# A change to a kernel

A Trainium2 kernel in raw Bass. Each change is traced through the code before it is run; then its result is given, and at the end why.

## The inputs

From the reference program:

~~~python
kernel_name = 'mk_flamingo_gated_d2_seqx_r8_b98d10'
~~~

The reference program's inputs, by name, type and shape:

~~~text
x: float32 [32, 128, 128]
ctx_1024: float32 [32, 128, 128]
g_xattn: float32 [2]
g_ffn: float32 [2]
L0_xattn_Wq: float32 [128, 128]
L0_xattn_bq: float32 [128]
L0_xattn_Wk: float32 [128, 128]
L0_xattn_bk: float32 [128]
L0_xattn_Wv: float32 [128, 128]
L0_xattn_bv: float32 [128]
L0_xattn_Wo: float32 [128, 128]
L0_xattn_bo: float32 [128]
L0_ffn_ln_scale: float32 [128]
L0_ffn_ln_bias: float32 [128]
L0_ffn_attn_w: float32 [128, 128]
L0_ffn_attn_b: float32 [128]
L0_ffn_gate_w: float32 [8, 128]
L0_ffn_w1: float32 [8, 128, 512]
L0_ffn_b1: float32 [8, 512]
L0_ffn_w2: float32 [8, 512, 128]
L0_ffn_b2: float32 [8, 128]
L0_ffn_next_w: float32 [128, 128]
L0_ffn_next_b: float32 [128]
L1_xattn_Wq: float32 [128, 1024]
L1_xattn_Wk: float32 [128, 1024]
L1_xattn_Wv: float32 [128, 1024]
L1_xattn_Wo: float32 [1024, 128]
L1_xattn_bo: float32 [128]
L1_ffn_router_w: float32 [8, 128]
L1_ffn_gate_w: float32 [8, 352, 128]
L1_ffn_up_w: float32 [8, 352, 128]
L1_ffn_down_w: float32 [8, 128, 352]
~~~

## The kernel

This version passes the check below. Parts that the changes do not touch are left out, as marked.

~~~python
from contextlib import ExitStack
import numpy as np
import concourse.bass as bass
from concourse import mybir
ALU = mybir.AluOpType
ACT = mybir.ActivationFunctionType
# ... lines 7 to 12 stand in the diff
PAIRS = B // 2
H = 16
D0 = P // H
G = 32
HD1 = 64
E = 8
H0 = 4
I1 = 352
CHUNKS = ((0, 128), (128, 128), (256, 96))
EPS = 1e-5
# ... lines 23 to 28 stand in the diff
    for n, (lhsT, rhs) in enumerate(pairs):
        last = nc.tensor.matmul(out, lhsT, rhs, start=start and n == 0, stop=stop and n == len(pairs) - 1,
                                skip_group_check=True)
# ... lines 32 to 34 left out
def load_and_prepare(nc, ctx, A, k):
    def sb(name, shape, dt=F32):
        return ctx.enter_context(nc.sbuf_tensor(name, shape, dt))
    k.x_sb = sb("x_sb", [P, B + AHEAD, ROW])
# ... lines 39 to 41 left out
    k.ident = sb("ident", [P, P])
# ... lines 43 to 65 left out
    k.up_hi = sb("up_hi", [P, E, I1], F16)
# ... lines 67 to 74 stand in the diff
    with ExitStack() as tmp:
        def tb(name, shape, dt=F32):
            return tmp.enter_context(nc.sbuf_tensor(name, shape, dt))
        def sem(name):
            return tmp.enter_context(nc.semaphore(name))
        small = tb("small", [P, 6, P])
        big = tb("big", [P, 3, H * HD1])
# ... lines 82 to 88 stand in the diff
        gu = tb("gu", [P, 2, 3, E, P])
        down = k.cT[:, :, :, :].rearrange("p a b n -> p (a b n)").bitcast(F32)[:, 0:E * I1].rearrange("p (e i) -> p e i", e=E)
        banks = [tmp.enter_context(nc.psum_tensor(f"setup_bank{n}", [P, 512], F32)) for n in range(8)]
        small_landed, big_landed, gu_landed = sem("small_landed"), sem("big_landed"), sem("gu_landed")
        g_landed, tg_ready, zeroed, const_ready = sem("g_landed"), sem("tg_ready"), sem("zeroed"), sem("const_ready")
        moved_ready, evacuated = sem("moved_ready"), sem("evacuated")
        split_hi, numbered, centred = sem("split_hi"), sem("numbered"), sem("centred")
# ... lines 96 to 111 left out
        for c, (c0, rows) in enumerate(CHUNKS):
# ... lines 113 to 123 left out
        total = {}
        with nc.Block() as block:
            @block.sync
            def _(sp):
                def load(dst, src, landed):
                    sp.dma_start(dst, src).then_inc(landed, 16)
                    total[landed.name] = total.get(landed.name, 0) + 16
                def on_all(v):
                    return v.rearrange("(a n) -> a n", a=1).broadcast_to([P, v.shape[0]])
                load(k.gates[:, 0:2], on_all(A["g_xattn"]), g_landed)
                load(k.gates[:, 2:4], on_all(A["g_ffn"]), g_landed)
                for n, name in enumerate(("L0_xattn_Wq", "L0_xattn_Wk", "L0_xattn_Wv", "L0_xattn_Wo",
                                          "L0_ffn_attn_w", "L0_ffn_next_w")):
# ... lines 137 to 144 stand in the diff
                for n, name in enumerate(("L1_xattn_Wq", "L1_xattn_Wk", "L1_xattn_Wv")):
                    load(big[:, n, :], A[name], big_landed)
                load(wo1[:, :, :], A["L1_xattn_Wo"].rearrange("(j p) n -> p j n", p=P), big_landed)
                for w, name in enumerate(("L1_ffn_gate_w", "L1_ffn_up_w")):
                    for c, (c0, rows) in enumerate(CHUNKS):
                        load(gu[0:rows, w, c, :, :], A[name][:, c0:c0 + rows, :].rearrange("e i h -> i e h"), gu_landed)
                load(down, A["L1_ffn_down_w"].rearrange("e h i -> h e i"), gu_landed)
                def column(v):
# ... lines 153 to 168 left out
            @block.gpsimd
            def _(pool):
                nc.gpsimd.memset(k.ident[:, :], 0.0).then_inc(zeroed, 1)
                nc.gpsimd.memset(k.stack_sel[:, :, :, :, :], 0.0).then_inc(zeroed, 1)
# ... lines 173 to 180 stand in the diff
                nc.gpsimd.affine_select(out=k.ident[:, :], in_=k.ident[:, :], compare_op=ALU.not_equal, fill=1.0,
                                        base=0, pattern=[[-1, P]], channel_multiplier=1).then_inc(const_ready, 1)
                nc.gpsimd.affine_select(out=k.pick_head[:, :, :], in_=k.pick_head[:, :, :], compare_op=ALU.not_equal,
                                        fill=1.0, base=0, pattern=[[-1, H], [0, P]], channel_multiplier=1)\
                    .then_inc(const_ready, 1)
                for n, copies in enumerate((slice(0, 4, 2), slice(1, 4, 2), slice(0, 2), slice(2, 4))):
                    part = k.stack_sel[:, n, :, copies, :]
                    nc.gpsimd.affine_select(out=part, in_=part, compare_op=ALU.not_equal, fill=1.0, base=0,
                                            pattern=[[-D0, H], [0, 2], [-1, D0]], channel_multiplier=1)\
                        .then_inc(const_ready, 1)
            @block.scalar
            def _(act):
                act.wait_ge(g_landed, 32)
                nc.scalar.activation(k.tg[:, :], k.gates[:, :], ACT.Tanh).then_inc(tg_ready, 1)
# ... lines 195 to 258 left out
    R = 4
    with ExitStack() as ctx:
        def sb(name, shape, dt=F32):
            return ctx.enter_context(nc.sbuf_tensor("l0_" + name, shape, dt))
        def sem(name):
            return ctx.enter_context(nc.semaphore("l0_" + name))
        carrier = sb("carrier", [P, 3])
        taker = sb("taker", [P, 2])
# ... lines 267 to 270 left out
        bias_row = sb("bias_row", [P, P])
# ... lines 272 to 280 left out
        sums = sb("sums", [P, 4 * P])
# ... lines 282 to 293 left out
        def row(t, n):
            return t[:, bass.ds(n, 1), 0:P].rearrange("p a n -> p (a n)")
# ... lines 296 to 307 left out
                def statistics(n, w):
                    nc.vector.bn_stats(bn[:, w, :], row(k.x_sb, n)).then_inc(bn_done, 1)
                    alone(nc, dve, carrier, bn_done, n + 1)
                    nc.vector.bn_aggr(stats[:, w, :], bn[:, w, :]).then_inc(stats_ready, 1)
                def transposed_lo(n):
                    dve.wait_ge(T_hi_ready, 2 * n + 2)
                    nc.vector.tensor_tensor(T_lo[:, :], front_bank[:, 0:P], T_hi[:, :], ALU.subtract).then_inc(T_lo_ready, 1)
                    nc.vector.tensor_tensor(row(k.cT_lo, n), front_bank[:, P:2 * P], row(k.cT_hi, n), ALU.subtract).then_inc(T_lo_ready, 1)
# ... lines 316 to 328 left out
                def maxima(n, r):
                    dve.wait_ge(scored, R * n + r + 1)
                    nc.vector.tensor_reduce(neg_max[:, 4 * r:4 * r + 4], score_bank[r][:, :].rearrange("p (j n) -> p j n", j=4),
                                            AX.X, ALU.max, negate=True).then_inc(max_ready, 1)
                def maxima_out(n):
                    dve.wait_ge(maxT_moved, n + 1)
                    nc.vector.tensor_copy(neg_maxT[0:H, :], misc_bank[0:H, P:2 * P]).then_inc(maxT_ready, 1)
# ... lines 336 to 575 left out
        def sb(name, shape, dt=F32):
            return ctx.enter_context(nc.sbuf_tensor("f0_" + name, shape, dt))
        def sem(name):
            return ctx.enter_context(nc.semaphore("f0_" + name))
# ... lines 580 to 583 left out
        var = sb("var", [P, 2, 2])
# ... lines 585 to 597 left out
        def row(n):
            return k.x_sb[:, bass.ds(n, 1), 0:P].rearrange("p a n -> p (a n)")
# ... lines 600 to 733 left out
def second_attention(nc, k):
    Q = 4
    with ExitStack() as ctx:
        def sb(name, shape, dt=F32):
            return ctx.enter_context(nc.sbuf_tensor("l1_" + name, shape, dt))
# ... lines 739 to 745 stand in the diff
        xn = sb("xn", [P, 2, P])
        bias_row = sb("bias_row", [P, P])
# ... lines 748 to 752 left out
        neg_max = sb("neg_max", [P, H])
# ... lines 754 to 770 stand in the diff
            return t[:, bass.ds(n, 1), 0:P].rearrange("p a n -> p (a n)")
        with nc.Block() as block:
            @block.vector
            def _(dve):
# ... lines 775 to 779 left out
                nc.vector.tensor_scalar(bias_row[:, :], k.bo[:, 1, :], k.tg[:, 1:2], None, ALU.mult).then_inc(primed, 1)
                nc.vector.memset(taker[:, :], 0.0).then_inc(summed, 4)
                nc.vector.memset(acc[:, :, :], 0.0).then_inc(x_done, 2)
# ... lines 783 to 788 stand in the diff
                    nc.vector.bn_aggr(stats[:, w, :], bn[:, w, :]).then_inc(stats_ready, 1)
                def transposed_lo(n):
                    dve.wait_ge(T_hi_ready, n + 1)
                    nc.vector.tensor_tensor(T_lo[:, :], tz_bank[:, 0:P], T_hi[:, :], ALU.subtract).then_inc(T_lo_ready, 1)
                def y_lo(n, w, q):
# ... lines 794 to 797 left out
                def maxima(n, w, q):
                    dve.wait_ge(scored, Q * n + q + 1)
                    nc.vector.tensor_reduce(neg_max[:, Q * q:Q * q + Q], a_ring(w, q)[:, :].rearrange("p (h n) -> p h n", h=Q),
                                            AX.X, ALU.max, negate=True).then_inc(max_ready, 1)
                def maxima_out(n, w):
                    dve.wait_ge(maxT_moved, n + 1)
                    nc.vector.tensor_copy(neg_maxT[0:H, :], a_ring(w, Q)[0:H, 0:P]).then_inc(maxT_ready, 1)
                def sums(n, w, m):
                    O = pv_bank[m % 2][:, 0:2 * (P + 1)].rearrange("p (h n) -> p h n", h=2)
                    dve.wait_ge(pv_done, 8 * n + m + 1)
                    nc.vector.reciprocal(inv[:, 2 * m:2 * m + 2], O[:, :, P]).then_inc(inv_ready, 1)
# ... lines 809 to 815 stand in the diff
                            nc.vector.tensor_scalar(total, O[:, h, 0:P], inv[:, j:j + 1], None, ALU.mult).then_inc(summed, 1)
                            continue
                        if m:
# ... lines 819 to 824 stand in the diff
                for q in range(Q):
                    y_lo(0, 0, q)
# ... lines 827 to 848 stand in the diff
                pool.wait_ge(summed, 4)
# ... lines 850 to 867 stand in the diff
                nc.scalar.activation(carrier[:, 2:3], carrier[:, 0:1], ACT.Exp).then_inc(exp_done, 2)
                def transposed_hi(n):
                    act.wait_ge(T_moved, n + 1)
                    nc.scalar.activation(T_hi[:, :], tz_bank[:, 0:P], ACT.Copy).then_inc(T_hi_ready, 1)
# ... lines 872 to 895 left out
            def _(pe):
# ... lines 897 to 930 left out
                def transpose_maxima(n, w):
                    pe.wait_ge(max_ready, Q * n + Q)
                    nc.tensor.transpose(a_ring(w, Q)[0:H, 0:P], neg_max[:, :], k.ident[:, :]).then_inc(maxT_moved, 1)
                def score_by_key(n, w, q):
# ... lines 935 to 940 left out
                                         start=h == 0, stop=False, skip_group_check=True)
# ... lines 942 to 951 stand in the diff
                    last.then_inc(pv_done, 1)
                transpose(0, 0, wait=False)
                for q in range(Q):
                    project_x(0, 0, q, wait=False)
                    project_context(0, 0, q)
# ... lines 957 to 1121 stand in the diff
    with ExitStack() as ctx:
        def sb(name, shape, dt=F32):
            return ctx.enter_context(nc.sbuf_tensor("f1_" + name, shape, dt))
        def sem(name):
            return ctx.enter_context(nc.semaphore("f1_" + name))
        rows = sb("rows", [P, TILES + 2 * U, ROW])
# ... lines 1128 to 1130 left out
        var = sb("var", [P, U])
# ... lines 1132 to 1140 left out
        taker = sb("taker", [P, 2 + U])
        token = sb("token", [P, U], mybir.dt.uint32)
        t_bank, *bank = [ctx.enter_context(nc.psum_tensor(f"f1_bank{n}", [P, 512], F32)) for n in range(1 + 2 * U)]
# ... lines 1144 to 1146 left out
        (primed, landed, bn_done, stats_ready, var_ready, rstd_ready, hn_ready, T_moved, T_hi_ready, T_lo_ready, gate_done, up_done,
         silu_ready, hid_ready, hidT_moved, hidT_ready, down_done, token_ready, result_ready, result_free, stored) = map(sem, names)
        PIECES = ((P, slice(0, 2)), (CHUNKS[2][1], slice(2, 3)))
        def row(n):
            return rows[:, bass.ds(n, 1), 0:P].rearrange("p a n -> p (a n)")
        with nc.Block() as block:
# ... lines 1153 to 1170 stand in the diff
                    for v in range(U):
                        nc.vector.bn_aggr(stats[:, v, :], bn[:, v, :]).then_inc(stats_ready, 1)
                    dve.wait_ge(stats_ready, U * i + U)
                    nc.vector.tensor_scalar(var[:, :], stats[:, :, 1], EPS, None, ALU.add).then_inc(var_ready, 1)
                def normalised(i):
                    dve.wait_ge(rstd_ready, i + 1)
                    for v in range(U):
                        nc.vector.tensor_scalar(hn[:, v, :], row(U * i + v), stats[:, v, 0:1], rstd[:, v:v + 1],
                                                ALU.subtract, ALU.mult).then_inc(hn_ready, 1)
                def transposed_lo(i):
                    dve.wait_ge(T_hi_ready, i + 1)
                    nc.vector.tensor_tensor(T_lo[:, :], t_bank[:, 0:U * P], T_hi[:, :], ALU.subtract).then_inc(T_lo_ready, 1)
# ... lines 1183 to 1297 left out
def build(nc, A, out):
    with ExitStack() as ctx:
        k = Setup()
        load_and_prepare(nc, ctx, A, k)
# ... lines 1302 to 1308 stand in the diff
          'L0_ffn_w1', 'L0_ffn_b1', 'L0_ffn_w2', 'L0_ffn_b2', 'L0_ffn_next_w', 'L0_ffn_next_b', 'L1_xattn_Wq', 'L1_xattn_Wk',
# ... lines 1310 to 1323 left out
~~~

## The check

Each version is built for the chip and then run in the instruction-level simulator with its race detector on. The run must end, and the outputs must be finite and agree with the reference within bounds. A version can fail by a data race, a semaphore race, a deadlock, NaN or inf, wrong values, a read of memory that it has not written, or a refusal by the build. The simulator fills memory that was never written with NaN and refuses most reads of bytes that still belong to an earlier tile.

## Change 1, to the kernel above

~~~diff
--- before.py
+++ after.py
@@ -7,6 +7,7 @@
 F32 = mybir.dt.float32
 F16 = mybir.dt.float16
 BF16 = mybir.dt.bfloat16
+I32 = mybir.dt.int32
 AX = mybir.AxisListType
 P = 128
 B = 32
@@ -23,6 +24,9 @@
 TILES = B + E - 1
 AHEAD = 8
 TILES_STEP = 3
+LISTED = TILES + 2 * TILES_STEP
+REGION = B * P + P
+CONSTS = 3 + 3 * E + TILES_STEP
 ROW = P + 4
 def both_products(nc, out, pairs, start=True, stop=True):
     last = None
@@ -67,8 +71,10 @@
     k.up_lo = sb("up_lo", [P, E, I1], F16)
     k.downT = sb("downT", [P, 3, E, P])
     k.routerT = sb("routerT", [P, E])
-    k.tile_expert = sb("tile_expert", [1, TILES // TILES_STEP], mybir.dt.int32)
-    k.sorted_rows = nc.dram_tensor("sorted_rows", ((TILES + 6) * P, ROW), F32, kind="Internal").ap()
+    k.tile_expert = sb("tile_expert", [1, TILES // TILES_STEP], I32)
+    k.tile_row = sb("tile_row", [1, LISTED], I32)
+    k.empty_row = sb("empty_row", [P, ROW])
+    k.expert_rows = nc.dram_tensor("expert_rows", (E * REGION + (LISTED - B) * P, ROW), F32, kind="Internal").ap()
     k.rows_cleared = ctx.enter_context(nc.semaphore("rows_cleared"))
     k.x_landed = ctx.enter_context(nc.semaphore("x_landed"))
     k.ffn0_landed = ctx.enter_context(nc.semaphore("ffn0_landed"))
@@ -82,7 +88,6 @@
         bigT = tb("bigT", [P, 3, 8, P])
         wo1 = tb("wo1", [P, 8, P])
         numbers = tb("numbers", [P, B], mybir.dt.int32)
-        empty_row = tb("empty_row", [P, ROW])
         router = tb("router", [E, P])
         router_c = tb("router_c", [E, P])
         router_bn = tb("router_bn", [E, 8])
@@ -137,8 +142,8 @@
                     load(small[:, n, :], A[name], small_landed)
                 load(router[:, :], A["L1_ffn_router_w"], small_landed)
                 sp.wait_ge(zeroed, 9)
-                sp.dma_start(k.sorted_rows.rearrange("(j p) w -> p j w", p=P),
-                             empty_row[:, :].rearrange("p (a w) -> p a w", a=1).broadcast_to([P, TILES + 6, ROW])).then_inc(k.rows_cleared, 16)
+                sp.dma_start(k.expert_rows[E * REGION:, :].rearrange("(j p) w -> p j w", p=P),
+                             k.empty_row[:, :].rearrange("p (a w) -> p a w", a=1).broadcast_to([P, LISTED - B, ROW])).then_inc(k.rows_cleared, 16)
                 for b0 in range(0, B, 8):
                     load(k.x_sb[:, b0:b0 + 8, 0:P], A["x"][b0:b0 + 8].rearrange("b t d -> t b d"), k.x_landed)
                     load(k.ctx_sb[:, b0:b0 + 8, :], A["ctx_1024"][b0:b0 + 8].rearrange("b t d -> t b d"), k.x_landed)
@@ -173,8 +178,8 @@
                 nc.gpsimd.memset(k.pick_head[:, :, :], 0.0).then_inc(zeroed, 1)
                 nc.gpsimd.memset(k.x_sb[:, B:B + AHEAD, :], 0.0).then_inc(zeroed, 1)
                 nc.gpsimd.memset(k.x_sb[:, 0:B, P:ROW], 0.0).then_inc(zeroed, 1)
-                nc.gpsimd.memset(empty_row[:, 0:P], 0.0).then_inc(zeroed, 1)
-                nc.gpsimd.memset(empty_row[:, P:ROW], float(B * P)).then_inc(zeroed, 1)
+                nc.gpsimd.memset(k.empty_row[:, 0:P], 0.0).then_inc(zeroed, 1)
+                nc.gpsimd.memset(k.empty_row[:, P:ROW], float(B * P)).then_inc(zeroed, 1)
                 nc.gpsimd.iota(numbers[:, :], pattern=[[P, B]], base=0, channel_multiplier=1).then_inc(zeroed, 1)
                 nc.gpsimd.memset(k.ctx_sb[:, B:B + 3, :], 0.0).then_inc(zeroed, 1)
                 pool.wait_ge(zeroed, 9)
@@ -739,7 +744,7 @@
         def sem(name):
             return ctx.enter_context(nc.semaphore("l1_" + name))
         carrier = sb("carrier", [P, 3])
-        taker = sb("taker", [P, 2])
+        taker = sb("taker", [P, 8])
         bn = sb("bn", [P, 2, 6])
         stats = sb("stats", [P, 2, 2])
         work = sb("work", [P, 2, 4])
@@ -754,17 +759,50 @@
         neg_maxT = sb("neg_maxT", [P, P], BF16)
         probs = sb("probs", [P, H, P])
         inv = sb("inv", [P, H])
-        acc = sb("acc", [P, 2, P])
+        acc = sb("acc", [P, 2, ROW])
+        rows = sb("rows", [P, 2, ROW])
+        rowsT = sb("rowsT", [P, 2, P])
+        logits = sb("logits", [P, 2, E])
+        best = sb("best", [P, 2])
+        equal = sb("equal", [P, 2, E])
+        less8 = sb("less8", [P, E])
+        first = sb("first", [P, 2])
+        onehot = sb("onehot", [P, 2, E], BF16)
+        before = sb("before", [P, P], BF16)
+        ones = sb("ones", [P, P], BF16)
+        ranks = sb("ranks", [P, 3, E])
+        place = sb("place", [P, 2, E])
+        slot = sb("slot", [P, 2])
+        slot_i = sb("slot_i", [P, 2], mybir.dt.uint32)
+        region = sb("region", [P, E])
+        ends = sb("ends", [P, E])
+        tiles_i = sb("tiles_i", [1, E], I32)
+        tiles = sb("tiles", [1, E])
+        upto = sb("upto", [1, 2, 4 + E])
+        skip = sb("skip", [1, E])
+        tile_no_i = sb("tile_no_i", [1, LISTED, E], I32)
+        tile_no = sb("tile_no", [1, LISTED, E])
+        passed = sb("passed", [1, LISTED, E])
+        skipped = sb("skipped", [1, LISTED, E])
+        owner = sb("owner", [1, LISTED])
+        offset = sb("offset", [1, LISTED])
+        digit = sb("digit", [1, TILES_STEP])
+        digits = sb("digits", [1, LISTED // TILES_STEP, TILES_STEP])
+        code = sb("code", [1, LISTED // TILES_STEP])
+        ends_i = sb("ends_i", [1, E], I32)
         tz_bank, y_bank = (ctx.enter_context(nc.psum_tensor(f"l1_{name}", [P, 512], F32)) for name in ("tz", "y"))
         a_bank, b_bank, pv_bank = (
             [ctx.enter_context(nc.psum_tensor(f"l1_{name}{n}", [P, 512], F32)) for n in range(2)]
             for name in ("a", "b", "pv"))
         names = ("primed bn_done stats_ready norm_step xn_ready bias_added T_moved T_hi_ready T_lo_ready y_done Y_hi_ready "
                  "Y_lo_ready z_done Z_ready scored max_ready maxT_moved maxT_ready shifted exp_done pv_done inv_ready "
-                 "summed x_done").split()
+                 "summed x_done consts ones_ready rowsT_moved rowsT_ready routed chosen chose ranked placing slots_ready scattered "
+                 "tiling ends_ready filled").split()
         (primed, bn_done, stats_ready, norm_step, xn_ready, bias_added, T_moved, T_hi_ready, T_lo_ready, y_done, Y_hi_ready,
          Y_lo_ready, z_done, Z_ready, scored, max_ready, maxT_moved, maxT_ready, shifted, exp_done, pv_done, inv_ready,
-         summed, x_done) = map(sem, names)
+         summed, x_done, consts, ones_ready, rowsT_moved, rowsT_ready, routed, chosen, chose, ranked, placing, slots_ready, scattered,
+         tiling, ends_ready, filled) = map(sem, names)
+        SIDE = 2 * (P + 1)
         def a_ring(w, unit):
             return a_bank[(w * (Q + 1) + unit) % 2]
         def row(t, n):
@@ -783,6 +821,15 @@
                 dve.wait_ge(primed, 6)
                 dve.wait_ge(summed, 4)
                 dve.wait_ge(x_done, 2)
+                nc.vector.memset(ones[:, :], 1.0).then_inc(consts, 1)
+                nc.vector.memset(upto[:, :, 0:4], 0.0).then_inc(consts, 1)
+                for e in range(E):
+                    nc.vector.memset(less8[:, e:e + 1], float(e - E)).then_inc(consts, 1)
+                    nc.vector.memset(region[:, e:e + 1], float(e * REGION)).then_inc(consts, 1)
+                    nc.vector.memset(ends[:, e:e + 1], float(e * REGION)).then_inc(consts, 1)
+                for n in range(TILES_STEP):
+                    nc.vector.memset(digit[:, n:n + 1], float(E ** n)).then_inc(consts, 1)
+                dve.wait_ge(consts, CONSTS)
                 def statistics(n, w):
                     nc.vector.bn_stats(bn[:, w, :], row(k.x_sb, n)).then_inc(bn_done, 1)
                     alone(nc, dve, carrier, bn_done, n + 1)
@@ -809,7 +856,7 @@
                     if m == 0:
                         dve.wait_ge(bias_added, n + 1)
                     dve.wait_ge(inv_ready, 8 * n + m + 1)
-                    for h, total in enumerate((row(k.x_sb, n), acc[:, w, :])):
+                    for h, total in enumerate((row(k.x_sb, n), acc[:, w, 0:P])):
                         j = 2 * m + h
                         if m == 0 and h == 1:
                             dve.wait_ge(x_done, n + 1)
@@ -819,6 +866,45 @@
                             dve.wait_ge(summed, 16 * n + j + 3)
                         nc.vector.scalar_tensor_tensor(out=total, in0=O[:, h, 0:P], scalar=inv[:, j:j + 1], in1=total,
                                                        op0=ALU.mult, op1=ALU.add).then_inc(summed, 1)
+                def rows_transposed(j, v):
+                    dve.wait_ge(rowsT_moved, 2 * j + v + 1)
+                    nc.vector.tensor_copy(rowsT[:, v, :], pv_bank[v][:, SIDE:SIDE + P]).then_inc(rowsT_ready, 1)
+                def logits_out(j):
+                    dve.wait_ge(routed, j + 1)
+                    nc.vector.tensor_copy(logits[:, :, :].rearrange("p v e -> p (v e)"), pv_bank[0][:, SIDE:SIDE + 2 * E]).then_inc(chosen, 1)
+                def each(t):
+                    return t.rearrange("p (v a) -> p v a", a=1).broadcast_to([P, 2, E])
+                def both(t):
+                    return t.rearrange("p (a e) -> p a e", a=1).broadcast_to([P, 2, E])
+                def choose(j, part):
+                    dve.wait_ge(chosen, 4 * j + part + 1)
+                    if part == 0:
+                        nc.vector.tensor_reduce(best[:, :], logits[:, :, :], AX.X, ALU.max).then_inc(chosen, 1)
+                    elif part == 1:
+                        nc.vector.tensor_tensor(equal[:, :, :], logits[:, :, :], each(best[:, :]), ALU.is_equal).then_inc(chosen, 1)
+                    elif part == 2:
+                        nc.vector.tensor_tensor(equal[:, :, :], equal[:, :, :], both(less8[:, :]), ALU.mult).then_inc(chosen, 1)
+                def chosen_out(j, part):
+                    if part == 0:
+                        dve.wait_ge(chosen, 4 * j + 4)
+                        nc.vector.tensor_reduce(first[:, :], equal[:, :, :], AX.X, ALU.min).then_inc(chose, 1)
+                    else:
+                        dve.wait_ge(chose, 2 * j + 1)
+                        nc.vector.tensor_tensor(onehot[:, :, :], both(less8[:, :]), each(first[:, :]), ALU.is_equal).then_inc(chose, 1)
+                def ranks_out(j):
+                    dve.wait_ge(ranked, j + 1)
+                    nc.vector.tensor_copy(ranks[:, :, :].rearrange("p v e -> p (v e)"), pv_bank[0][:, SIDE:SIDE + 3 * E]).then_inc(placing, 1)
+                def put(j, part):
+                    dve.wait_ge(placing, 5 * j + part + 1)
+                    if part == 0:
+                        nc.vector.tensor_tensor(place[:, :, :], ranks[:, 0:2, :], both(ends[:, :]), ALU.add).then_inc(placing, 1)
+                    elif part == 1:
+                        nc.vector.tensor_tensor(place[:, :, :], place[:, :, :], onehot[:, :, :], ALU.mult).then_inc(placing, 1)
+                    elif part == 2:
+                        nc.vector.tensor_reduce(slot[:, :], place[:, :, :], AX.X, ALU.add).then_inc(placing, 1)
+                    elif part == 3:
+                        nc.vector.tensor_copy(slot_i[:, :], slot[:, :]).then_inc(slots_ready, 1)
+                        nc.vector.tensor_tensor(ends[:, :], ends[:, :], ranks[:, 2, :], ALU.add).then_inc(placing, 1)
                 statistics(0, 0)
                 statistics(1, 1)
                 transposed_lo(0)
@@ -827,22 +913,101 @@
                     maxima(0, 0, q)
                 maxima_out(0, 0)
                 transposed_lo(1)
-                with dve.Fori(0, PAIRS) as i:
+                def step(n, u, route=None):
+                    f, w, j = n + 1, 1 - u, route
+                    for q in range(Q):
+                        y_lo(f, w, q)
+                        if q:
+                            for h in range(2):
+                                if j is not None and u == 0:
+                                    if q == 1:
+                                        rows_transposed(j, h)
+                                    elif (q, h) == (2, 0):
+                                        logits_out(j)
+                                    elif q == 2:
+                                        choose(j, 0)
+                                    else:
+                                        choose(j, 1 + h)
+                                elif j is not None:
+                                    if (q, h) == (1, 0):
+                                        ranks_out(j)
+                                    elif q == 1:
+                                        put(j, 0)
+                                    elif q == 2:
+                                        put(j, 1 + h)
+                                    elif h == 0:
+                                        put(j, 3)
+                                sums(n, u, 2 * q - 2 + h)
+                        else:
+                            dve.wait_ge(xn_ready, n + 1)
+                            statistics(n + 2, u)
+                        maxima(f, w, q)
+                    transposed_lo(f + 1)
+                    maxima_out(f, w)
+                    if j is not None and u == 0:
+                        chosen_out(j, 0)
+                    sums(n, u, 2 * Q - 2)
+                    if j is not None and u == 0:
+                        chosen_out(j, 1)
+                    sums(n, u, 2 * Q - 1)
+                step(0, 0)
+                step(1, 1)
+                with dve.Fori(1, PAIRS) as i:
                     for u in range(2):
-                        n, f, w = 2 * i + u, 2 * i + u + 1, 1 - u
-                        for q in range(Q):
-                            y_lo(f, w, q)
-                            if q:
-                                sums(n, u, 2 * q - 2)
-                                sums(n, u, 2 * q - 1)
-                            else:
-                                dve.wait_ge(xn_ready, n + 1)
-                                statistics(n + 2, u)
-                            maxima(f, w, q)
-                        transposed_lo(f + 1)
-                        maxima_out(f, w)
-                        sums(n, u, 2 * Q - 2)
-                        sums(n, u, 2 * Q - 1)
+                        step(2 * i + u, u, i - 1)
+                j = PAIRS - 1
+                for v in range(2):
+                    rows_transposed(j, v)
+                logits_out(j)
+                for part in range(3):
+                    choose(j, part)
+                for part in range(2):
+                    chosen_out(j, part)
+                ranks_out(j)
+                for part in range(4):
+                    put(j, part)
+                done = [0]
+                def then(ins):
+                    done[0] += 1
+                    ins.then_inc(tiling, 1)
+                    dve.wait_ge(tiling, done[0])
+                dve.wait_ge(placing, 5 * PAIRS)
+                nc.vector.tensor_copy(ends_i[:, :], ends[0:1, :]).then_inc(ends_ready, 1)
+                then(nc.vector.scalar_tensor_tensor(out=tiles_i[:, :], in0=ends[0:1, :], scalar=float(P - 1), in1=region[0:1, :],
+                                                    op0=ALU.add, op1=ALU.subtract))
+                then(nc.vector.tensor_scalar(tiles_i[:, :], tiles_i[:, :], 7, None, ALU.arith_shift_right))
+                then(nc.vector.tensor_copy(tiles[:, :], tiles_i[:, :]))
+                nc.vector.tensor_copy(tile_no[:, :, :], tile_no_i[:, :, :]).then_inc(ends_ready, 1)
+                nc.vector.tensor_scalar(skip[:, :], tiles[:, :], float(-P), float(REGION), ALU.mult, ALU.add).then_inc(ends_ready, 1)
+                then(nc.vector.tensor_copy(upto[:, 0, 4:4 + E], tiles[:, :]))
+                for n in range(3):
+                    old, new, d = upto[:, n % 2], upto[:, 1 - n % 2], 2 ** n
+                    then(nc.vector.tensor_tensor(new[:, 4:4 + E], old[:, 4:4 + E], old[:, 4 - d:4 - d + E], ALU.add))
+                over_tiles = lambda t: t.rearrange("p (a e) -> p a e", a=1).broadcast_to([1, LISTED, E])
+                dve.wait_ge(ends_ready, 3)
+                then(nc.vector.tensor_tensor(passed[:, :, :], over_tiles(upto[:, 1, 4:4 + E]), tile_no[:, :, :], ALU.is_le))
+                nc.vector.tensor_tensor(skipped[:, :, :], passed[:, :, :], over_tiles(skip[:, :]), ALU.mult).then_inc(ends_ready, 1)
+                then(nc.vector.tensor_reduce(owner[:, :], passed[:, :, :], AX.X, ALU.add))
+                dve.wait_ge(ends_ready, 4)
+                nc.vector.tensor_reduce(offset[:, :], skipped[:, :, :], AX.X, ALU.add).then_inc(ends_ready, 1)
+                then(nc.vector.scalar_tensor_tensor(out=digits[:, :, :], in0=owner[:, :].rearrange("p (s n) -> p s n", n=TILES_STEP), scalar=float(E - 1),
+                                                    in1=digit[:, :].rearrange("p (a n) -> p a n", a=1).broadcast_to([1, LISTED // TILES_STEP, TILES_STEP]),
+                                                    op0=ALU.min, op1=ALU.mult))
+                dve.wait_ge(ends_ready, 5)
+                nc.vector.scalar_tensor_tensor(out=k.tile_row[:, :], in0=tile_no[:, :, 0], scalar=float(P), in1=offset[:, :],
+                                               op0=ALU.mult, op1=ALU.add).then_inc(ends_ready, 1)
+                then(nc.vector.tensor_reduce(code[:, :], digits[:, :, :], AX.X, ALU.add))
+                then(nc.vector.scalar_tensor_tensor(out=k.tile_expert[:, :], in0=code[:, 1:TILES // TILES_STEP + 1], scalar=float(E ** TILES_STEP),
+                                                    in1=code[:, 0:TILES // TILES_STEP], op0=ALU.mult, op1=ALU.add))
+                dve.wait_ge(ends_ready, 6)
+            @block.sync
+            def _(sp):
+                sp.wait_ge(ends_ready, 1)
+                _, rows_from = nc.values_load_multi_w_load_instructions(ends_i[:, :], [mybir.EngineType.SP], min_val=0,
+                                                                        max_val=(E - 1) * REGION + B * P)
+                for start in rows_from:
+                    sp.dma_start(k.expert_rows[bass.ds(start, P), :], k.empty_row[:, :]).then_inc(filled, 16)
+                sp.wait_ge(filled, 16 * E)
             @block.gpsimd
             def _(pool):
                 pool.wait_ge(primed, 6)
@@ -850,18 +1015,47 @@
                 def normal(n, w):
                     pool.wait_ge(stats_ready, n + 1)
                     normalise(nc, pool, stats[:, w, :], row(k.x_sb, n), xn[:, w, :], work[:, w, :], norm_step, 3 * n).then_inc(xn_ready, 1)
+                nc.gpsimd.memset(before[:, :], 1.0).then_inc(ones_ready, 1)
+                nc.gpsimd.iota(tile_no_i[:, :, :], pattern=[[1, LISTED], [0, E]], base=0, channel_multiplier=0).then_inc(consts, 1)
+                pool.wait_ge(ones_ready, 1)
+                nc.gpsimd.affine_select(out=before[:, :], in_=before[:, :], compare_op=ALU.is_gt, fill=0.0, base=0,
+                                        pattern=[[1, P]], channel_multiplier=-1).then_inc(ones_ready, 1)
+                def take(column, semaphore, value):
+                    pool.wait_ge(semaphore, value)
+                    nc.gpsimd.tensor_tensor(taker[:, column:column + 1], taker[:, 0:1], taker[:, 0:1], ALU.add)
+                def bias(n, column):
+                    take(column, xn_ready, n + 1)
+                    nc.gpsimd.tensor_tensor(row(k.x_sb, n), row(k.x_sb, n), bias_row[:, :], ALU.add).then_inc(bias_added, 1)
+                def scatter(j):
+                    take(1, slots_ready, j + 1)
+                    for v in range(2):
+                        nc.gpsimd.indirect_dma_start(k.expert_rows[:, :], bass.IndirectOffsetOnAxis(slot_i[:, v:v + 1], 0),
+                                                     rows[:, v, :], None).then_inc(scattered, 16)
+                def rows_out(n, u, j=None):
+                    if j is not None:
+                        take(2, scattered, 32 * j + 32)
+                    take(6 + u, summed, 16 * n + 20)
+                    nc.gpsimd.tensor_tensor(rows[:, u, :].rearrange("p (a n) -> p a n", a=1), k.x_sb[:, bass.ds(n, 1), :],
+                                            acc[:, u, :].rearrange("p (a n) -> p a n", a=1), ALU.add).then_inc(x_done, 1)
+                def pair(i, j=None):
+                    bias(2 * i, 4)
+                    pool.wait_ge(T_moved, 2 * i + 1)
+                    normal(2 * i + 2, 0)
+                    bias(2 * i + 1, 5)
+                    pool.wait_ge(T_moved, 2 * i + 2)
+                    normal(2 * i + 3, 1)
+                    if j is not None:
+                        scatter(j)
+                    rows_out(2 * i, 0, j)
+                    rows_out(2 * i + 1, 1)
                 normal(0, 0)
                 normal(1, 1)
-                with pool.Fori(0, PAIRS) as i:
-                    for u in range(2):
-                        n = 2 * i + u
-                        pool.wait_ge(xn_ready, n + 1)
-                        nc.gpsimd.tensor_tensor(row(k.x_sb, n), row(k.x_sb, n), bias_row[:, :], ALU.add).then_inc(bias_added, 1)
-                        pool.wait_ge(T_moved, n + 1)
-                        normal(n + 2, u)
-                        pool.wait_ge(summed, 16 * n + 20)
-                        nc.gpsimd.tensor_tensor(taker[:, 1:2], taker[:, 0:1], taker[:, 0:1], ALU.add)
-                        nc.gpsimd.tensor_tensor(row(k.x_sb, n), row(k.x_sb, n), acc[:, u, :], ALU.add).then_inc(x_done, 1)
+                pair(0)
+                pool.wait_ge(k.rows_cleared, 16)
+                with pool.Fori(1, PAIRS) as i:
+                    pair(i, i - 1)
+                scatter(PAIRS - 1)
+                pool.wait_ge(scattered, 16 * B)
             @block.scalar
             def _(act):
                 act.wait_ge(primed, 6)
@@ -942,10 +1136,30 @@
                     last = both_products(nc, out[:, :], [(row(c, n), y[:, w, Q * q:Q * q + Q, :].rearrange("p h n -> p (h n)"))
                                                          for c, y in ((k.cT_hi, Y_hi), (k.cT_hi, Y_lo), (k.cT_lo, Y_hi))], start=False)
                     last.then_inc(shifted, 1)
-                def weigh(n, w, m):
+                def route_transpose(j, v):
+                    pe.wait_ge(x_done, 2 * j + v + 3)
+                    nc.tensor.transpose(pv_bank[v][:, SIDE:SIDE + P], rows[:, v, 0:P], k.ident[:, :]).then_inc(rowsT_moved, 1)
+                def route_logits(j):
+                    pe.wait_ge(rowsT_ready, 2 * j + 2)
+                    for v in range(2):
+                        last = nc.tensor.matmul(pv_bank[0][:, SIDE + v * E:SIDE + v * E + E], rowsT[:, v, :], k.routerT[:, :], start=True, stop=True)
+                    last.then_inc(routed, 1)
+                def route_ranks(j):
+                    pe.wait_ge(chose, 2 * j + 2)
+                    for v, parts in enumerate(([(before, 0)], [(before, 1), (ones, 0)], [(ones, 0), (ones, 1)])):
+                        last = both_products(nc, pv_bank[0][:, SIDE + v * E:SIDE + v * E + E], [(t[:, :], onehot[:, u, :]) for t, u in parts])
+                    last.then_inc(ranked, 1)
+                def weigh(n, w, m, route=None):
                     if m % 2 == 0:
                         pe.wait_ge(exp_done, Q * n + m // 2 + 3)
                     pe.wait_ge(summed, 16 * n + 2 * m + 2)
+                    if route is not None:
+                        if w == 0 and m < 2:
+                            route_transpose(route, m)
+                        elif w == 0 and m == 2:
+                            route_logits(route)
+                        elif w == 1 and m == 0:
+                            route_ranks(route)
                     for h in range(2):
                         last = nc.tensor.matmul(pv_bank[m % 2][:, h * (P + 1):(h + 1) * (P + 1)], probs[:, 2 * m + h, :],
                                                 Z[:, w, 2 * m + h, :], start=True, stop=True)
@@ -957,165 +1171,34 @@
                     score_by_query(0, 0, q, wait=False)
                 transpose_maxima(0, 0)
                 transpose(1, 1)
-                with pe.Fori(0, PAIRS) as i:
+                def step(n, u, route=None):
+                    f, w = n + 1, 1 - u
+                    for q in range(Q):
+                        project_x(f, w, q)
+                        score_by_key(n, u, q)
+                        if q == 1:
+                            pe.wait_ge(Z_ready, Q * n + Q)
+                        if q:
+                            weigh(n, u, 2 * q - 2, route)
+                        project_context(f, w, q)
+                        if q:
+                            weigh(n, u, 2 * q - 1, route)
+                        score_by_query(f, w, q)
+                    transpose(f + 1, u)
+                    weigh(n, u, 2 * Q - 2)
+                    weigh(n, u, 2 * Q - 1)
+                    transpose_maxima(f, w)
+                step(0, 0)
+                step(1, 1)
+                pe.wait_ge(consts, CONSTS)
+                pe.wait_ge(ones_ready, 2)
+                with pe.Fori(1, PAIRS) as i:
                     for u in range(2):
-                        n, f, w = 2 * i + u, 2 * i + u + 1, 1 - u
-                        for q in range(Q):
-                            project_x(f, w, q)
-                            score_by_key(n, u, q)
-                            if q == 1:
-                                pe.wait_ge(Z_ready, Q * n + Q)
-                            if q:
-                                weigh(n, u, 2 * q - 2)
-                            project_context(f, w, q)
-                            if q:
-                                weigh(n, u, 2 * q - 1)
-                            score_by_query(f, w, q)
-                        transpose(f + 1, u)
-                        weigh(n, u, 2 * Q - 2)
-                        weigh(n, u, 2 * Q - 1)
-                        transpose_maxima(f, w)
-def route(nc, k):
-    N = 4
-    STEPS = B // N
-    BE = B * E
-    LISTED = TILES // TILES_STEP * 8
-    with ExitStack() as ctx:
-        def sb(name, shape, dt=F32):
-            return ctx.enter_context(nc.sbuf_tensor("r_" + name, shape, dt))
-        def sem(name):
-            return ctx.enter_context(nc.semaphore("r_" + name))
-        xs = sb("xs", [P, 2, N, P])
-        xT = sb("xT", [P, 2, N * P])
-        best = sb("best", [P, B])
-        equal = sb("equal", [P, B, E])
-        less8 = sb("less8", [P, E])
-        first = sb("first", [P, B])
-        onehot = sb("onehot", [P, B, E], BF16)
-        before = sb("before", [P, P], BF16)
-        ones = sb("ones", [P, P], BF16)
-        totals = sb("totals", [P, B, E])
-        runs = sb("runs", [P, 2, 16 + B, E])
-        tiles_i = sb("tiles_i", [P, E], mybir.dt.int32)
-        tiles = sb("tiles", [P, E])
-        ends = sb("ends", [P, 2, 4 + E])
-        place = sb("place", [P, B, E])
-        slot = sb("slot", [P, B])
-        slot_i = sb("slot_i", [P, B], mybir.dt.uint32)
-        tile_no = sb("tile_no", [1, LISTED, E])
-        tile_no_i = sb("tile_no_i", [1, LISTED, E], mybir.dt.int32)
-        passed = sb("passed", [1, LISTED, E])
-        digit = sb("digit", [1, 8])
-        packed = sb("packed", [1, LISTED // 8])
-        owner = sb("owner", [1, LISTED])
-        bank = [ctx.enter_context(nc.psum_tensor(f"r_bank{n}", [P, 512], F32)) for n in range(5)]
-        names = "primed ones_ready copied T_moved xT_ready routed chose ranked step slots_ready scattered".split()
-        primed, ones_ready, copied, T_moved, xT_ready, routed, chose, ranked, step, slots_ready, scattered = map(sem, names)
-        with nc.Block() as block:
-            @block.scalar
-            def _(act):
-                with act.Fori(0, STEPS // 2) as i:
-                    for w in range(2):
-                        act.wait_ge(T_moved, 2 * i + w + 1)
-                        nc.scalar.activation(xs[:, w, :, :], k.x_sb[:, bass.ds(2 * N * i + N * w, N), 0:P], ACT.Copy).then_inc(copied, 1)
-            @block.tensor
-            def _(pe):
-                pe.wait_ge(primed, 18)
-                logits = bank[4][:, 0:BE]
-                with pe.Fori(0, STEPS // 2) as i:
-                    for w in range(2):
-                        pe.wait_ge(copied, 2 * i + w + 1)
-                        pe.wait_ge(xT_ready, 2 * i + w + 1)
-                        for u in range(N):
-                            last = nc.tensor.transpose(bank[w][:, u * P:u * P + P], xs[:, w, u, :], k.ident[:, :])
-                        last.then_inc(T_moved, 1)
-                    for w in range(2):
-                        pe.wait_ge(xT_ready, 2 * i + w + 3)
-                        for u in range(N):
-                            last = nc.tensor.matmul(bank[4][:, bass.ds((2 * N * i + N * w + u) * E, E)], xT[:, w, u * P:u * P + P],
-                                                    k.routerT[:, :], start=True, stop=True)
-                        last.then_inc(routed, 1)
-                pe.wait_ge(chose, 1)
-                pe.wait_ge(ones_ready, 2)
-                oh = onehot[:, :, :].rearrange("p b e -> p (b e)")
-                nc.tensor.matmul(bank[2][:, 0:BE], before[:, :], oh, start=True, stop=True).then_inc(ranked, 1)
-                nc.tensor.matmul(bank[3][:, 0:BE], ones[:, :], oh, start=True, stop=True).then_inc(ranked, 1)
-            @block.gpsimd
-            def _(pool):
-                nc.gpsimd.memset(before[:, :], 1.0).then_inc(ones_ready, 1)
-                nc.gpsimd.iota(tile_no_i[:, :, :].rearrange("p (s n) e -> p s n e", n=8), pattern=[[TILES_STEP, TILES // TILES_STEP], [1, 8], [0, E]], base=0, channel_multiplier=0).then_inc(primed, 1)
-                pool.wait_ge(ones_ready, 1)
-                nc.gpsimd.affine_select(out=before[:, :], in_=before[:, :], compare_op=ALU.is_gt, fill=0.0, base=0,
-                                        pattern=[[1, P]], channel_multiplier=-1).then_inc(ones_ready, 1)
-                pool.wait_ge(slots_ready, 1)
-                pool.wait_ge(k.rows_cleared, 16)
-                for b in range(B):
-                    nc.gpsimd.indirect_dma_start(k.sorted_rows[:, :], bass.IndirectOffsetOnAxis(slot_i[:, b:b + 1], 0),
-                                                 k.x_sb[:, b, :], None).then_inc(scattered, 16)
-                pool.wait_ge(scattered, 16 * B)
-            @block.vector
-            def _(dve):
-                nc.vector.memset(ones[:, :], 1.0).then_inc(primed, 1)
-                for n in range(8):
-                    nc.vector.memset(digit[:, n:n + 1], float(E ** n) if n < 2 * TILES_STEP else 0.0).then_inc(primed, 1)
-                for e in range(E):
-                    nc.vector.memset(less8[:, e:e + 1], float(e - E)).then_inc(primed, 1)
-                nc.vector.memset(runs[:, :, 0:16, :], 0.0).then_inc(T_moved, 1)
-                nc.vector.memset(ends[:, :, 0:4], 0.0).then_inc(T_moved, 1)
-                nc.vector.memset(first[:, 0:1], 0.0).then_inc(xT_ready, 2)
-                with dve.Fori(0, STEPS // 2) as i:
-                    for w in range(2):
-                        dve.wait_ge(T_moved, 2 * i + w + 3)
-                        nc.vector.tensor_copy(xT[:, w, :], bank[w][:, :]).then_inc(xT_ready, 1)
-                steps = [0]
-                def then(ins):
-                    steps[0] += 1
-                    ins.then_inc(step, 1)
-                    dve.wait_ge(step, steps[0])
-                def over(t, axis):
-                    return t.rearrange("p (a e) -> p a e", a=1).broadcast_to([P, B, E]) if axis == 1 else \
-                        t.rearrange("p (b a) -> p b a", a=1).broadcast_to([P, B, E])
-                dve.wait_ge(routed, STEPS)
-                dve.wait_ge(primed, 18)
-                logits = bank[4][:, 0:BE].rearrange("p (b e) -> p b e", b=B)
-                then(nc.vector.tensor_reduce(best[:, :], logits, AX.X, ALU.max))
-                then(nc.vector.tensor_tensor(equal[:, :, :], logits, over(best[:, :], 2), ALU.is_equal))
-                then(nc.vector.tensor_tensor(place[:, :, :], equal[:, :, :], over(less8[:, :], 1), ALU.mult))
-                then(nc.vector.tensor_reduce(first[:, :], place[:, :, :], AX.X, ALU.min))
-                nc.vector.tensor_tensor(onehot[:, :, :], over(less8[:, :], 1), over(first[:, :], 2), ALU.is_equal).then_inc(chose, 1)
-                dve.wait_ge(ranked, 2)
-                dve.wait_ge(chose, 1)
-                nc.vector.tensor_copy(totals[:, :, :], bank[3][:, 0:BE].rearrange("p (b e) -> p b e", b=B)).then_inc(chose, 1)
-                then(nc.vector.tensor_copy(runs[:, 0, 16:16 + B, :], bank[3][:, 0:BE].rearrange("p (b e) -> p b e", b=B)))
-                for n in range(5):
-                    old, new, d = runs[:, n % 2], runs[:, 1 - n % 2], 2 ** n
-                    then(nc.vector.tensor_tensor(new[:, 16:16 + B, :], old[:, 16:16 + B, :], old[:, 16 - d:16 - d + B, :], ALU.add))
-                run = runs[:, 1]
-                then(nc.vector.tensor_scalar(tiles_i[:, :], run[:, 16 + B - 1, :], float(P - 1), None, ALU.add))
-                then(nc.vector.tensor_scalar(tiles_i[:, :], tiles_i[:, :], 7, None, ALU.arith_shift_right))
-                then(nc.vector.tensor_copy(tiles[:, :], tiles_i[:, :]))
-                then(nc.vector.tensor_copy(ends[:, 0, 4:4 + E], tiles[:, :]))
-                for n in range(3):
-                    old, new, d = ends[:, n % 2], ends[:, 1 - n % 2], 2 ** n
-                    then(nc.vector.tensor_tensor(new[:, 4:4 + E], old[:, 4:4 + E], old[:, 4 - d:4 - d + E], ALU.add))
-                end = ends[:, 1, 4:4 + E]
-                then(nc.vector.tensor_tensor(tiles[:, :], end, tiles[:, :], ALU.subtract))
-                then(nc.vector.tensor_scalar(tiles[:, :], tiles[:, :], float(P), None, ALU.mult))
-                then(nc.vector.tensor_tensor(totals[:, :, :], run[:, 16:16 + B, :], totals[:, :, :], ALU.subtract))
-                then(nc.vector.tensor_tensor(place[:, :, :], totals[:, :, :], over(tiles[:, :], 1), ALU.add))
-                then(nc.vector.tensor_tensor(place[:, :, :], bank[2][:, 0:BE].rearrange("p (b e) -> p b e", b=B), place[:, :, :], ALU.add))
-                then(nc.vector.tensor_tensor(place[:, :, :], place[:, :, :], onehot[:, :, :], ALU.mult))
-                then(nc.vector.tensor_reduce(slot[:, :], place[:, :, :], AX.X, ALU.add))
-                nc.vector.tensor_copy(slot_i[:, :], slot[:, :]).then_inc(slots_ready, 1)
-                then(nc.vector.tensor_copy(tile_no[:, :, :], tile_no_i[:, :, :]))
-                ends_all = end[0:1, :].rearrange("p (a e) -> p a e", a=1).broadcast_to([1, LISTED, E])
-                then(nc.vector.tensor_tensor(passed[:, :, :], ends_all, tile_no[:, :, :], ALU.is_le))
-                then(nc.vector.tensor_reduce(owner[:, :], passed[:, :, :], AX.X, ALU.add))
-                then(nc.vector.tensor_scalar(owner[:, :], owner[:, :], float(E - 1), None, ALU.min))
-                by_step = owner[:, :].rearrange("p (s n) -> p s n", n=8)
-                then(nc.vector.tensor_tensor(by_step, by_step, digit[:, :].rearrange("p (a n) -> p a n", a=1).broadcast_to([1, LISTED // 8, 8]), ALU.mult))
-                then(nc.vector.tensor_reduce(packed[:, :], by_step, AX.X, ALU.add))
-                then(nc.vector.tensor_copy(k.tile_expert[:, :], packed[:, :]))
+                        step(2 * i + u, u, i - 1)
+                for v in range(2):
+                    route_transpose(PAIRS - 1, v)
+                route_logits(PAIRS - 1)
+                route_ranks(PAIRS - 1)
 def second_ffn(nc, k, out):
     U = TILES_STEP
     STEPS = TILES // U
@@ -1153,18 +1236,21 @@
             @block.sync
             def _(sp):
                 with sp.Fori(0, STEPS + 2) as i:
-                    sp.wait_ge(landed, 16 * (i + 1))
-                    sp.dma_start(rows[:, bass.ts(i, U), :],
-                                 k.sorted_rows[bass.ts(i, U * P), :].rearrange("(j p) w -> p j w", p=P)).then_inc(landed, 16)
+                    _, starts = nc.values_load_multi_w_load_instructions(k.tile_row[0:1, bass.ts(i, U)], [mybir.EngineType.SP], min_val=0,
+                                                                         max_val=E * REGION + (LISTED - B - 1) * P)
+                    sp.wait_ge(landed, 16 * U * (i + 1))
+                    for v in range(U):
+                        sp.dma_start(rows[:, bass.ds(U * i + v, 1), :].rearrange("p a w -> p (a w)"),
+                                     k.expert_rows[bass.ds(starts[v], P), :]).then_inc(landed, 16)
             @block.vector
             def _(dve):
                 nc.vector.memset(carrier[:, 0:2], 0.0).then_inc(primed, 1)
-                nc.vector.memset(var[:, :], 1.0).then_inc(landed, 16)
+                nc.vector.memset(var[:, :], 1.0).then_inc(landed, 16 * U)
                 nc.vector.memset(half[:, :], -0.5).then_inc(result_ready, U)
                 dve.wait_ge(primed, 1)
-                dve.wait_ge(landed, 16)
+                dve.wait_ge(landed, 16 * U)
                 def statistics(i):
-                    dve.wait_ge(landed, 16 * (i + 2))
+                    dve.wait_ge(landed, 16 * U * (i + 2))
                     for v in range(U):
                         nc.vector.bn_stats(bn[:, v, :], row(U * i + v)).then_inc(bn_done, 1)
                     alone(nc, dve, carrier, bn_done, U * i + U)
@@ -1302,7 +1388,6 @@
         first_attention(nc, k)
         first_ffn(nc, k)
         second_attention(nc, k)
-        route(nc, k)
         second_ffn(nc, k, out.rearrange("b t d -> (b t) d"))
 _NAMES = ['x', 'ctx_1024', 'g_xattn', 'g_ffn', 'L0_xattn_Wq', 'L0_xattn_bq', 'L0_xattn_Wk', 'L0_xattn_bk', 'L0_xattn_Wv',
           'L0_xattn_bv', 'L0_xattn_Wo', 'L0_xattn_bo', 'L0_ffn_ln_scale', 'L0_ffn_ln_bias', 'L0_ffn_attn_w', 'L0_ffn_attn_b',
~~~

### Trace

1. Hunks in order.
- Constants: LISTED = 39+6 = 45, REGION = 4224, CONSTS = 3+24+3 = 30.
- Setup: `k.tile_row` is new, `k.empty_row` becomes persistent, and `k.expert_rows` (8·4224 + 13·128 = 35456 rows) replaces `sorted_rows`. The clearing DMA covers only rows from 33792.
- `second_attention`: `taker` widens to 8 and `acc` to ROW. About 30 small tiles and 14 semaphores are added. SIDE = 258 in the `pv` banks.
- DVE: constants, routing helpers, `step`, two peeled steps, loop 1..15, tail, tile tables.
- SP: a new block fills eight region ends.
- Pool: `before`, `tile_no_i`, scatter, `rows_out`, `pair`.
- PE: `route_transpose`, `route_logits`, `route_ranks` inside `weigh`.
- `route` is removed. `second_ffn` loads three tiles per step from `tile_row`.

2. Constants. Does `consts` reach 30? DVE gives ones 1, upto 1, 3·8 = 24 and digits 3, which is 29; the Pool `iota` gives 1. The total is 30, and both DVE and PE wait for the full total, so the mixed incrementers leave no ambiguity. `ones_ready` reaches 2 before PE reads `before`.

3. Row addressing. A tile t owned by expert e, with T tiles before e, gets 128t + Σ(4224 − 128·tiles) = 4224e + 128(t−T). Past the last tile it gets 33792 + 128(t−total). The total is at least 32 and t at most 44, so the last offset is 12·128, inside the 13 cleared tiles. `max_val` is the same number. Could a partial last tile be unwritten? SP fills 128 rows from `ends`. For count 4096 this ends at exactly 4224, so it stays in the region, and it never meets a scattered row.

4. Tables. `upto` goes 0→1→0→1 and is read at index 1. Its zero pads are 4 wide and the largest shift is 4. `code` has 15 entries; slices 1:14 and 0:13 give the 13 values of `tile_expert`, at most 511·512+511, exact in fp32. Each RAW inside the tail has `then` or an `ends_ready` wait: `passed` waits 3, `offset` 4, `tile_row` 5, end 6. SP waits for 1, which is the `ends_i` copy, issued first on DVE.

5. Pool and DVE counts. `x_done` starts at 2, and `rows_out(n)` makes it n+3. `route_transpose(j,v)` waits 2j+v+3, which is row 2j+v. For j=0 these are 3 and 4; for j=15 they are 33 and 34, and the last is 31+3 = 34. Is `acc[:,u]` free? `sums(n)` waits `x_done` n+1, which is `rows_out(n−2)`. Its four pad columns come from the whole-tile memset, so they are written.

6. Can `scatter(j)` before `rows_out(2i)` stall the loop? At i=1 scatter(0) needs `slots_ready` 1, which DVE gives in step(3), q=3. That step needs `x_done` 4, reached in pair(0), and bias 3, issued before the scatter. Rows 4 and 5 are normalised before it as well. No cycle is found. For i=15 the dependencies are the same, and scatter(15) comes after the loop, with DVE's straight tail feeding it.

7. Reuse of `rows` and `slot_i`. `rows_out(2i,0,j)` waits `scattered` 32j+32, the full count of both DMAs, and `summed` 16n+20. The latter follows DVE's copies of the transposes, hence PE's reads. Routing of j+1 begins only after that `rows_out`, so `put(j+1,3)` cannot overwrite `slot_i` under the earlier scatter. `chosen` gains 4 per j, `placing` 5 and `chose` 2, as the waits say.

8. PSUM flags. SIDE+128 = 386 fits the bank. A `start=True` clears bits over the whole bank, but `weigh` has single-product groups, and `route_ranks` issues each accumulation group back to back. No open group loses its bits.

9. PSUM sharing in time. Before the PE write to the side, `pe.wait_ge(summed, 16 * n + 2 * m + 2)` shows DVE done with bank m%2 for m−2. What holds PE's next write while DVE reads the side? Take j=0, n=2, m=0. `route_transpose(0,0)` writes `pv_bank[0][:, 258:386]` and increments `rowsT_moved` to 1. PE then issues at once the two `weigh` matmuls into `pv_bank[0][:, 0:258]`. DVE runs `dve.wait_ge(rowsT_moved, 2 * j + v + 1)`, then the `tensor_copy` from `pv_bank[0][:, SIDE:SIDE + P]`. There is no `pv_done` wait before that copy; the wait sits in `sums`, later.

10. Is there an indirect order? PE between the transpose and the matmuls has no wait, and `rowsT_ready` is asked only at m=2. So the DVE read and the PE write of one bank, on all four quadrants, are unordered. The bytes are disjoint. The Trainium skill's PSUM page says that such a pair collides even at disjoint columns, and that guarding must be by bank and quadrant.

11. The same at m=2: `route_logits` increments `routed`, then `weigh(2,0,2)` writes bank 0 at once. DVE at (q,h) = (2,0) has done `y_lo` and is likely waiting on `routed`, so `logits_out` reads bank 0 during those matmuls. In step(3), `ranks_out` against `weigh(3,1,0)` is alike. For every i from 1 to 15 the pattern repeats. In the tail it does not occur: no `weigh` follows, and `route_logits` and `route_ranks` wait on DVE results.

12. Does the visible code elsewhere keep banks apart? `transposed_lo` in the first attention waits `T_hi_ready` 2n+2, both ACT reads, before its first read of `front_bank`. `weigh` alternates two banks with a wait on the reader. This fits bank-wide exclusion, though whole-bank byte ordering would allow much of it too.

13. `second_ffn` and space. `landed` starts at 48 and gains 48 per step; SP waits 48(i+1), DVE 48(i+2), and 15 steps read 45 entries. The growth of about 10 KiB per partition in `second_attention` cannot be totalled, since much is left out. GpSimd touches no PSUM, and the new operands are in SBUF or read PSUM on DVE.

14. Weighing. Arithmetic, counts, addresses and reuse close. What remains open is PE writing a `pv` bank while DVE copies the side of that bank, first at step 2 and likely on an ordinary schedule. The forecast is a bank conflict; the doubt is whether the detector objects to disjoint bytes of one bank.

Verdict before the run: it fails with a data race (chance of passing: 41 in 100).

### Result

The version failed with a data race.

~~~text
PsumBankConflict: PSUM bank conflict (core 0): DVE READ(l1_pv0) and the earlier PE WRITE(l1_pv0) both use PSUM bank 6, partitions 0-31, and nothing orders them: the earlier instruction is PE instruction #3962 and engine DVE is only synchronized with PE instructions through #3960.
Prior Instruction I-4732 :  PE Matmult out=[dt.float32@l1_pv0_set+129:[[512, 128], [1, 129]]] in=[dt.float32@l1_Z_set+129:[[4128, 128], [1, 129]], dt.float32@l1_probs_set+128:[[2048, 128], [1, 128]]] start_tensor_calc=True stop_tensor_calc=True tile_size=(128, 128) tile_position=(0, 0)  update:S[l1_pv_done]++1
Current Instruction I-3394 : DVE TensorCopy wait:S[l1_rowsT_moved]>=R[DVE_tmp_3391] out=[dt.float32@l1_rowsT_set:[[256, 128], [1, 128]]] in=[dt.float32@l1_pv0_set+258:[[512, 128], [1, 128]]]  update:S[l1_rowsT_ready]++1
~~~

## Trying a fix

Steps 9 to 11 found it: DVE's rowsT copy of l1_pv0 is ordered through PE #3960, not #3962, the weigh matmul at +129. Side reads need pv_done first. Conversely, the tail's route_transpose(15, 0) needs summed 516, because sums(31, 6) may still read that bank.

~~~diff
--- before.py
+++ after.py
@@ -920,4 +920,6 @@
                         if q:
                             for h in range(2):
+                                if j is not None:
+                                    dve.wait_ge(pv_done, 8 * n + 2 * q - 1 + h)
                                 if j is not None and u == 0:
                                     if q == 1:
@@ -1196,4 +1198,5 @@
                     for u in range(2):
                         step(2 * i + u, u, i - 1)
+                pe.wait_ge(summed, 16 * B + 4)
                 for v in range(2):
                     route_transpose(PAIRS - 1, v)
~~~

The DVE wait is the one that the following sums already makes; it adds no cycle, because PE reaches the `weigh` that it counts without needing the DVE instruction now held behind the wait, and the next weigh on that bank waits for that sums. The PE total is 4 + 16 * 32 = 516, which DVE reaches without the tail. The remaining risk is a second fault outside the PSUM banks, such as the dynamic row DMAs, the table arithmetic or memory space, that the early stop hid. Chance of passing: 77 in 100.

The patched version passed the check.

The pass confirms that the DVE-PE conflict is gone; the patched version was not run on a chip. The patch cures it but adds more order than needed: four of the twelve `pv_done` waits per loop pass guard PSUM reads. Seven of the other eight hold `choose` and `put`, which touch only SBUF, until a `weigh` that they do not need has completed. The last one, at `u` 1, `q` 3 and `h` 1, has only the following `sums` behind it and repeats its wait. No run tested the tail's `summed` wait alone, so its need rests on the code. The text before the run says that `route_transpose(15, 0)` needs 516, but 514 is enough: `sums(31, 6)` brings `summed` to 514, and the last two increments come from `sums(31, 7)`, which reads `pv_bank[1]`.

## Why change 1 failed

The deciding rule is exclusion by bank and quadrant. It comes from the message and from the Trainium skill's PSUM page. An increment from the transpose, or from a routing matmul, says nothing of the `weigh` matmuls issued after it.

A chip would be harmed if the accesses overlap in time: that page says a TensorE write with a VectorE read raises `PSUM_COLLISION` even at disjoint columns, and colliding reads mostly return wrong data.

In the earlier passing kernel, routing ran in its own block with its own banks.

The trace in hindsight. The forecast was right. Step 9 decided it and named the reported pair; step 10 gave the rule.

Step 11's "In the tail it does not occur" holds only for DVE's reads of the side columns; it is false for PE writes against any DVE read of `pv_bank[0]`. `route_transpose(15, 0)` waits `x_done` 33, given by `rows_out(30)`, and PE's last `summed` wait is 16·31+14+2 = 512, met before `sums(31, 6)`. So that transpose can write `pv_bank[0]` while DVE still reads it. The failing run did not reach this; the patched version closes it by waiting for `summed` 516.

The result settles step 14's doubt: the checker does object to disjoint bytes of one bank. Step 12's reading of `T_hi_ready` as "both ACT reads" rested on left-out lines. The `logits_out` and `ranks_out` conflicts of step 11 follow from the code, but no run reported them; the patched version has waits for both.

To carry over. When a change puts new PE output into spare columns of a PSUM bank already in use, check every access to that bank against every other engine's access to the same quadrants of it, whatever the columns. Include the writes issued just after the awaited increment and the first writes after a loop.
